# A change to a kernel

A Trainium2 kernel in raw Bass. Each change is traced through the code before it is run; then its result is given, and at the end why.

## The inputs

From the reference program:

~~~python
kernel_name = 'mk_decoder_preln_d1_seqx_r8_b1de40'
~~~

The reference program's inputs, by name, type and shape:

~~~text
x: float32 [4, 256, 256]
ctx_2048: float32 [4, 256, 256]
L0_attn_w_attn: float32 [256, 384]
L0_attn_w_proj: float32 [256, 256]
L0_attn_norm_w: float32 [256]
L0_xattn_q_w: float32 [256, 256]
L0_xattn_q_b: float32 [256]
L0_xattn_k_w: float32 [256, 256]
L0_xattn_k_b: float32 [256]
L0_xattn_v_w: float32 [256, 256]
L0_xattn_v_b: float32 [256]
L0_xattn_k_img_w: float32 [256, 256]
L0_xattn_k_img_b: float32 [256]
L0_xattn_v_img_w: float32 [256, 256]
L0_xattn_v_img_b: float32 [256]
L0_xattn_o_w: float32 [256, 256]
L0_xattn_o_b: float32 [256]
L0_xattn_norm_q_w: float32 [256]
L0_xattn_norm_k_w: float32 [256]
L0_xattn_norm_k_img_w: float32 [256]
L0_ffn_gate_weight: float32 [8, 256]
L0_ffn_gate_up_weights: float32 [8, 352, 256]
L0_ffn_down_weights: float32 [8, 256, 176]
L0_ffn_shared_gate_up: float32 [704, 256]
L0_ffn_shared_down: float32 [256, 352]
~~~

## The kernel

This version passes the check below. Parts that the changes do not touch are left out, as marked.

~~~python
from contextlib import ExitStack
import concourse.bass as bass
from concourse import mybir
ALU = mybir.AluOpType
ACT = mybir.ActivationFunctionType
AX = mybir.AxisListType
F32 = mybir.dt.float32
F32R = mybir.dt.float32r
BF16 = mybir.dt.bfloat16
U32 = mybir.dt.uint32
P = 128
B, S, D = 4, 256, 256
TT = S // P
KC = D // P
NH, HD, NKV = 16, 16, 4
GQ = NH // NKV
QKV = D + 2 * NKV * HD
E, F, FS = 8, 176, 352
FT = E * F + FS
NCH = -(-FT // P)
# ... lines 21 to 27 left out
VW = 32
Q_BIAS, K_BIAS, V_BIAS, O_BIAS, Q_NORM, K_NORM, A_NORM = range(7)
class Signal:
    def __init__(self, sem, per):
        self.sem, self.per = sem, per
    def __call__(self, it, k):
        return self.sem, it * self.per + k
class Ring:
    def __init__(self, banks, ready, uses, wrap=True):
        self.banks, self.ready_sem, self.total = banks, ready, len(uses)
        self.place, last = {}, [None] * len(banks)
        for i, (key, reader) in enumerate(uses):
# ... lines 40 to 42 left out
        for key, reader in uses[:len(banks)]:
            if self.place[key][2] is None and wrap:
                self.place[key][2] = last[self.place[key][1]] + (-1,)
    def bank(self, key):
        return self.banks[self.place[key][1]]
    def ready(self, it, key):
        return self.ready_sem, it * self.total + self.place[key][0] + 1
    def wait_free(self, pe, it, key):
        if self.place[key][2] is None:
            return
        signal, k, *before = self.place[key][2]
        if before:
            if isinstance(it, int) and it == 0:
                return
# ... lines 57 to 70 stand in the diff
    out_v = a["out"].rearrange("b (t p) d -> b p t d", p=P)
    def by_row_chunk(name):
        return a[name].rearrange("(c p) n -> p c n", p=P)
    with ExitStack() as ctx:
        def sb(name, shape, dt=F32):
            return ctx.enter_context(nc.sbuf_tensor(name, shape, dt))
        def sem(name):
            return ctx.enter_context(nc.semaphore(name))
        def sig(name, per):
            return Signal(sem(name), per)
        wqkv = [sb("wqkv_" + s, [P, KC, QKV], F32R) for s in "hl"]
        wp = [sb("wp_" + s, [P, KC, D], F32R) for s in "hl"]
        wq = [sb("wq_" + s, [P, KC, D], F32R) for s in "hl"]
# ... lines 84 to 90 left out
        rows = sb("rows", [P, 7, D])
        rope_c = sb("rope_c", [P, TT, HD])
        rope_s = sb("rope_s", [P, TT, HD])
        ident = sb("ident", [P, P])
# ... lines 95 to 98 left out
        iota_e = sb("iota_e", [P, E])
        neghalf = sb("neghalf", [P, TT])
        eps = sb("eps", [P, 2, TT])
        idle = sb("idle", [P, 1])
        x_in, x1, x2 = (sb(n, [P, TT, D]) for n in ("x_in", "x1", "x2"))
        xn = sb("xn", [P, TT, D])
        xT = [sb("xT_" + s, [P, KC, S], F32R) for s in "hl"]
        fT = [sb("fT_" + s, [P, KC, S], F32R) for s in "hl"]
        ctxT = sb("ctxT", [P, KC, S])
        cT = [sb("cT_" + s, [P, KC, S], F32R) for s in "hl"]
        bn, mv = sb("bn", [P, TT, 6]), sb("mv", [P, TT, 2])
        ve, rstd = sb("ve", [P, TT]), sb("rstd", [P, TT])
        rot, rot2 = (sb(n, [P, TT, (NH + NKV) * HD]) for n in ("rot", "rot2"))
        res = sb("res", [P, TT, D])
# ... lines 113 to 121 left out
        mx = sb("mx", [P, NH, 3])
# ... lines 123 to 130 left out
        cpT = stage[0:3 * E, 0, 2 * S:2 * S + P].bitcast(BF16)
# ... lines 132 to 134 left out
        gt = sb("gt", [P, 6, TT, E])
        gm = sb("gm", [P, 3, TT])
        top, topi, topf = sb("top", [P, TT, 8]), sb("topi", [P, TT, 8], U32), sb("topf", [P, TT, 8])
        cp = sb("cp", [P, TT, 3, E], BF16)
        bank = [ctx.enter_context(nc.psum_tensor(f"bank{i}", [P, 512], F32)) for i in range(8)]
        Y = bank[7]
        w_loaded = [sem("w_loaded0"), sem("w_loaded1")]
        const_loaded, dve_const, pool_const = sem("const_loaded"), sem("dve_const"), sem("pool_const")
# ... lines 143 to 155 stand in the diff
        exp_ready, oT_ready = sig("exp_ready", 2 * NH), sig("oT_ready", 8)
        rden_ready, y_ready, yh_ready, yl_ready = sig("rden_ready", 4), sig("y_ready", 4), sig("yh_ready", 2), sig("yl_ready", 2)
        res_ready, x1_ready, x2_ready = sig("res_ready", 2), sig("x1_ready", 1), sig("x2_ready", 1)
        tanh_ready, fa_ready, fb_ready = (sig(n, NCH) for n in ("tanh_ready", "fa_ready", "fb_ready"))
        fc_ready, cb_ready = sig("fc_ready", NEC), sig("cb_ready", (NEC + 1) // 2)
# ... lines 161 to 174 stand in the diff
                    g_readers[f"{name}{kind}{g}"] = [(signal, k * NH + 4 * g + j + 1) for j in range(4)]
# ... lines 176 to 187 stand in the diff
        FR = Ring([bank[5], bank[6]], sem("f_ready"), f_uses, wrap=False)
# ... lines 189 to 194 left out
        NSMALL = len(pieces)
# ... lines 196 to 199 left out
        for c0 in range(0, NCH - 1, 3):
            c1 = min(c0 + 3, NCH - 1)
# ... lines 202 to 209 stand in the diff
        def staged(n):
# ... lines 211 to 216 left out
        CUT = {"q": (lambda t: heads(rot[:, t, 0:NH * HD]), stack, NH, QPOS),
# ... lines 218 to 222 left out
        def cut_rest(e, engine, which, it):
# ... lines 224 to 227 left out
            for t in range(TT):
                e.wait_ge(*middle_ready[which](it, t + 1))
                engine.tensor_tensor(blocks(which, t)[:, :, lpos], src(t), blocks(which, t)[:, :, mpos][:, :, 0], ALU.subtract)\
# ... lines 231 to 253 stand in the diff
            def load_piece(n):
                if n >= 2:
                    sp.wait_ge(wl_ready, n - 1)
# ... lines 257 to 261 left out
            sp.dma_start(ctxT[:], a["ctxT"][0]).then_inc(ctx_loaded.sem, 16)
            load_piece(1)
            sp.dma_start(rows[:].rearrange("p r d -> p (r d)"), a["rows"].rearrange("r d -> (r d)").partition_broadcast(P)).then_inc(const_loaded, 16)
            for dst, name in ((mask_q, "mask_q"), (mask_k, "mask_k"), (sel_exp, "sel_exp"), (iota_e, "iota_e")):
                sp.dma_start(dst[:], a[name]).then_inc(const_loaded, 16)
            for n in range(2, NPIECE):
                load_piece(n)
# ... lines 269 to 282 stand in the diff
        def _(e):
            A = nc.scalar
            def weight(n):
                e.wait_ge(w_loaded[n % 2], 16 * (n // 2 + 1))
                A.copy(pieces[n][1], staged(n)).then_inc(wh_ready, 1)
# ... lines 288 to 298 stand in the diff
                e.wait_ge(*source_ready)
                for t in range(TT):
                    A.copy(blocks(which, t)[:, :, hpos], src(t).unsqueeze(2).to_broadcast([P, nh, 3, HD])).then_inc(high_ready[which].sem, 1)
                for t in range(TT):
# ... lines 303 to 312 stand in the diff
            def sumsq(st, src, ready):
                r = RMS.index(st)
                def step(it):
                    e.wait_ge(*ready(it))
                    for t in range(TT):
                        ins = A.activation(rot2[:, t, 0:D // 2].bitcast(BF16), src(t), ACT.Square, scale=D ** -0.5, accum_out=ssq[:, r, t:t + 1])
                    ins.then_inc(ssq_ready.sem, 1)
# ... lines 320 to 322 left out
                def step(it, g):
                    for j in range(4):
                        key = (f"{st}{g}", j)
                        n = 4 * g + j + (NH if kind == "x" else 0)
                        e.wait_ge(*T.ready(it, key))
                        groups = max((n - PSLOTS) // 4 + 1, 0)
                        e.wait_ge(O.ready_sem, it * O.total + groups)
                        A.activation(prob[:, n % PSLOTS, 0:width], T.bank(key)[:, 0:width], ACT.Exp, scale=HD ** -0.5)\
                            .then_inc(exp_ready.sem, 1)
                return step
            def place_maxima(k):
                def step(it):
                    e.wait_ge(*nmT_ready(it, k + 1))
                    for r in range(3):
                        e.dma_start(QT[SW + r:SW + r + 1], nmT[r * NH:(r + 1) * NH]).then_inc(nm_placed.sem, 16)
                return step
            def y_high(kind):
                def step(it):
                    key = (kind + "_y", 0)
                    e.wait_ge(*G.ready(it, key))
# ... lines 343 to 349 stand in the diff
                     "self_proj": sumsq("self_proj", lambda t: G.bank(pb)[:, t * D:(t + 1) * D], lambda it: G.ready(it, pb)),
                     "self_nm": place_maxima(0), "x_nm": place_maxima(1), "self_attn": exps("self", S + P), "x_attn": exps("x", 2 * S), "self_y": y_high("self"), "x_y": y_high("x")}
            def ffn(it, n):
                if n < NCH:
                    r = P if CHUNKS[n] < NCH - 1 else FLAST
                    e.wait_ge(*FR.ready(it, ("gu", n)))
# ... lines 356 to 362 stand in the diff
                    j = CHUNKS[n] // 2
                    e.wait_ge(*FR.ready(it, ("cb", j)))
# ... lines 365 to 368 left out
                if 1 <= n <= NCH:
# ... lines 370 to 373 left out
                    if m >= 2:
# ... lines 375 to 381 stand in the diff
            def weight(n):
                e.wait_ge(wh_ready, n + 1)
                L.tensor_tensor(pieces[n][2], staged(n), pieces[n][1], ALU.subtract).then_inc(wl_ready, 1)
            def context_low(it):
                e.wait_ge(*ch_ready(it, 1))
# ... lines 387 to 396 stand in the diff
                def step(it):
                    e.wait_ge(*ssq_ready(it, r + 1))
                    L.tensor_tensor(ms[:, r], ssq[:, r], eps[:, 1], ALU.add).then_inc(ms_ready.sem, 1)
# ... lines 400 to 406 stand in the diff
                    m = n - 1
                    r = P if CHUNKS[m] < NCH - 1 else FLAST
                    e.wait_ge(*ah_ready(it, m + 1))
                    L.tensor_tensor(act_p[1][0:r, m % 2], act[0:r, m % 2], act_p[0][0:r, m % 2], ALU.subtract).then_inc(al_ready.sem, 1)
            L.memset(eps[:, 0], LN_EPS)
            L.memset(eps[:, 1], RMS_EPS)
# ... lines 413 to 426 stand in the diff
                        e.wait_ge(*x_loaded(it, 16))
                    else:
# ... lines 429 to 458 stand in the diff
                    V.tensor_tensor(heads(rot[:, t]), heads(ps[:, 0:n * HD]), rope_c[:, t].unsqueeze(1).to_broadcast([P, n, HD]), ALU.mult)
# ... lines 460 to 466 left out
            def ctx_kv(it):
                for t in range(TT):
                    key = ("ctx_kv", t)
                    e.wait_ge(*G.ready(it, key))
                    ps = G.bank(key)
# ... lines 472 to 477 left out
                def step(it):
                    e.wait_ge(*rms_ready(it, r + 1))
                    for t in range(TT):
                        ins = V.scalar_tensor_tensor(buf[:, t], buf[:, t], rrms[:, r, t:t + 1], rows[:, row], ALU.mult, ALU.mult)
                    ins.then_inc(normed.sem, 1)
                return step
            def evacuate(st, count, dst, ready):
                def step(it):
                    for i in range(count):
                        e.wait_ge(*G.ready(it, (st, i)))
                        out, signal = dst(i)
                        V.tensor_copy(out, G.bank((st, i))[0:SW, :].bitcast(BF16).rearrange("p (h s) -> p h s", s=S)).then_inc(signal.sem, 1)
# ... lines 490 to 506 stand in the diff
                    if kind == "self":
                        V.tensor_copy(nmx[:, 0], mx[:, :, 0])
                        V.tensor_tensor(nmx[:, 1], mx[:, :, 1], mx[:, :, 2], ALU.max).then_inc(nm_step.sem, 1)
# ... lines 510 to 521 left out
                def step(it):
                    key = (kind + "_nm", 0)
                    e.wait_ge(*G.ready(it, key))
                    V.tensor_copy(nmT[:], G.bank(key)[0:3 * NH, 0:S]).then_inc(nmT_ready.sem, 1)
# ... lines 526 to 528 left out
                def step(it, after):
                    for g in ((), (0,), (1,), (2, 3))[after]:
                        e.wait_ge(*O.ready(it, (st, g)))
                        V.tensor_copy(oT[:, g], O.bank((st, g))[:, 0:S]).then_inc(oT_ready.sem, 1)
# ... lines 533 to 547 left out
                def step(it):
                    key = (kind + "_y", 0)
                    e.wait_ge(*yh_ready(it, k + 1))
                    V.tensor_tensor(xT[1][:], two(G.bank(key)[:]), xT[0][:], ALU.subtract).then_inc(yl_ready.sem, 1)
                return step
            def self_proj(it):
# ... lines 554 to 561 left out
                V.tensor_tensor(x1[:], res[:], x_in[:], ALU.add).then_inc(x1_ready.sem, 1)
            def xq(it):
                key = ("xq", 0)
# ... lines 565 to 579 stand in the diff
                     "self_T": evacuate("self_T", 5, lambda i: (QT[0:SW, 4 * i - 4:4 * i], QT_ready) if i else (KT_s[0:SW], KTs_ready), None),
# ... lines 581 to 619 stand in the diff
                    r = P if c < NCH - 1 else FLAST
                    ps = FR.bank(("gu", n))
                    slot = act[0:r, n % 2]
                    if n == 0:
                        e.wait_ge(*FR.ready(it, ("gu", 0)))
                        V.tensor_copy(lgT[FLAST:FLAST + E, :], ps[FLAST:FLAST + E, 0:S]).then_inc(lgT_ready.sem, 1)
                    e.wait_ge(*tanh_ready(it, n + 1))
# ... lines 627 to 641 stand in the diff
            V.memset(QT[SW:P], 0.0)
# ... lines 643 to 646 left out
            e.wait_ge(dve_const, 1)
# ... lines 648 to 654 stand in the diff
                todo = [(c, i, j) for c in chunks for i, j in ((0, 0), (0, 1), (1, 0))]
                for n, (c, i, j) in enumerate(todo):
                    ins = e.matmul(out, lhs[i][0:rows_, c, lcols], rhs[j][0:rows_, c, rcols], start=first and n == 0, stop=n == len(todo) - 1,
                                   skip_group_check=True)
                return ins
            def tile(t):
                return slice(t * P, (t + 1) * P)
# ... lines 662 to 687 stand in the diff
                e.wait_ge(*cl_ready(it, 1))
# ... lines 689 to 692 left out
            def unstack(st, cuts):
                def step(it):
                    i = 0
                    for which in cuts:
                        _, stk, nh, _ = CUT[which]
# ... lines 698 to 721 left out
            def x_max(it, g):
                e.wait_ge(*QT_ready(it, 4 + g + 1))
                e.wait_ge(*KTx_ready(it, g + 1))
                for h in range(4 * g, 4 * g + 4):
# ... lines 726 to 730 left out
                    ins.then_inc(T.ready_sem, 1)
            def attn(kind):
# ... lines 733 to 738 stand in the diff
# ... lines 739 to 785 left out
                def step(it):
                    e.wait_ge(*oT_ready(it, 4 * (k + 1)))
                    for t in range(TT):
                        key = (kind + "_o", t)
                        G.wait_free(e, it, key)
                        for g in range(4):
                            ins = e.transpose(G.bank(key)[:, g * P:(g + 1) * P], oT[:, g, tile(t)], ident[:])
                        ins.then_inc(G.ready_sem, 1)
                return step
            def y_transposed(kind):
                k = 0 if kind == "self" else 1
                def step(it):
                    key = (kind + "_y", 0)
                    G.wait_free(e, it, key)
                    e.wait_ge(*y_ready(it, (k + 1) * TT))
                    for c in range(KC):
                        for t in range(TT):
                            ins = e.transpose(two(G.bank(key)[:])[:, c, tile(t)], xn[:, t, c * P:(c + 1) * P], ident[:])
# ... lines 804 to 817 stand in the diff
                     "self_max": self_max, "x_max": x_max, "self_nm": self_nm, "x_nm": x_nm,
# ... lines 819 to 831 stand in the diff
                    last = c == NCH - 1
                    FR.wait_free(e, it, key)
                    gc, uc = slice(c * P, GW if last else (c + 1) * P), slice(c * P, FT if last else (c + 1) * P)
                    ps = FR.bank(key)
                    product(ps[0:FLAST + E if last else P, 0:S], wg, gc, fT, slice(0, S), range(KC))
                    product(ps[0:FLAST if last else P, S:2 * S], wu, uc, fT, slice(0, S), range(KC)).then_inc(FR.ready_sem, 1)
                if n == 1:
                    e.wait_ge(*lgT_ready(it, 1))
                    FR.wait_free(e, it, ("router", 1))
                    for t in range(TT):
# ... lines 842 to 848 stand in the diff
                        ins = e.transpose(FR.bank(("router", 2))[0:3 * E, 0:P].bitcast(BF16)[:, tile(t)], cp[:, t].rearrange("p r e -> p (r e)"), identb[:])
                    ins.then_inc(FR.ready_sem, 1)
# ... lines 851 to 858 left out
                if n >= LAG:
# ... lines 860 to 864 left out
                    for t in range(TT):
                        for i, (ai, wi) in enumerate(((0, 0), (0, 1), (1, 0))):
                            ins = e.matmul(two(Y[:])[:, t], act_p[ai][0:r, m % 2, tile(t)], wd[wi][0:r, c, :],
# ... lines 868 to 874 stand in the diff
# ... lines 875 to 882 left out
    return {"rope_c": by_tile(np.repeat(cos, 2, axis=1)), "rope_s": by_tile(np.stack([-sin, sin], axis=-1).reshape(S, HD)),
# ... lines 884 to 887 left out
            "iota_e": np.tile(np.arange(E, dtype=np.float32), (P, 1))}
# ... lines 889 to 917 left out
~~~

## The check

Each version is built for the chip and then run in the instruction-level simulator with its race detector on. The run must end, and the outputs must be finite and agree with the reference within bounds. A version can fail by a data race, a semaphore race, a deadlock, NaN or inf, wrong values, a read of memory that it has not written, or a refusal by the build. The simulator fills memory that was never written with NaN and refuses most reads of bytes that still belong to an earlier tile. The race detector takes semaphore waits and drains, with what follows from them, as order. Queue order serves between TensorE's matmuls and transposes, except in the row-tile case below; on another engine it does not order a compute instruction's write after an earlier compute instruction's read, whatever the distance. It also counts as data races, when nothing orders them, two engines on one PSUM bank and 32-partition quadrant, reads included; two matmuls from different row tiles of one tiling mode into one bank and quadrant; and two Pool instructions in which different Q7 cores both read or both write the same 16 partitions, the cores being counted from each operand's start partition. A wait on an engine's compute instruction covers its earlier compute instructions. Most reads of SBUF or PSUM bytes last written under another tensor's name are refused, padding included.

## Change 1, to the kernel above

~~~diff
--- before.py
+++ after.py
@@ -57,14 +57,28 @@
             k -= signal.per
         pe.wait_ge(*signal(it, k))
 LAG = 2
-PLAN = """
-    ctx ln0 F ln0_T F qkv self_split ctx_kv F F self_T ctx_split self_max0 self_max1 F self_max2 self_max3 F
-    self_nm ctx_T F self_attn0 self_attn1 self_attn2 self_attn3 self_o F self_y self_proj ln1 F F ln1_T
-    xq x_split F F x_T x_max0 F x_max1 x_max2 x_max3 x_nm F x_attn0 x_attn1 x_attn2 x_attn3 x_o F x_y F
-    x_proj ln2 ln2_T""".split()
-BODY = [("ffn", PLAN[:i].count("F")) if st == "F" else st for i, st in enumerate(PLAN)]
-assert PLAN.count("F") == NCH + LAG
-ATTN = [st for st in BODY if isinstance(st, str)]
+PLAN = {
+    "tensor": """
+        self_T x_proj- self_max0 ln2_T- self_max1 F self_max2 F self_max3 F self_nm ctx_kv
+        self_attn0 self_attn1 self_attn2 self_attn3 F self_o F self_y self_proj F F ln1_T ctx_T xq F ln0_T+ F x_T
+        x_max0 qkv+ x_max1 F x_max2 x_max3 F x_nm F F x_attn0 x_attn1 F x_attn2 F x_attn3 F x_o x_y""",
+    "vector": """
+        self_T x_proj- ln2s- self_max0 self_max1 ln2n- self_max2 self_max3 ln2_T- self_max4 self_max5 self_max6 self_max7
+        F self_max8 self_max9 self_max10 self_max11 F self_max12 self_max13 self_max14 self_max15 r self_nm F r ctx_kv
+        r r self_attn0 r r r self_attn1 r r r self_attn2 r r r r r self_attn3 F self_o F self_y ctx_split self_proj
+        ln1s F F ln1n ln1_T ctx_T ln0s+ xq F ln0n+ x_split ln0_T+ F x_T
+        x_max0 x_max1 x_max2 x_max3 qkv+ x_max4 x_max5 x_max6 x_max7 F x_max8 x_max9 x_max10 x_max11
+        x_max12 x_max13 x_max14 x_max15 F x_nm F F x_attn0 x_attn1 F x_attn2 F x_attn3 F x_o self_split+ x_y stored-""",
+    "scalar": """
+        ctx_load+ ln2s- ln2_T- F F self_nm F ctx_kv ctx+ self_attn0 self_attn1 self_attn2 self_attn3 F self_y F self_proj
+        ln1s F ctx_split F ln1_T x_load+ ln0s+ xq F x_split ln0_T+ F F F x_nm F F x_attn0 x_attn1 F x_attn2 F x_attn3 F
+        self_split+ x_y"""}
+PLAN = {engine: plan.split() for engine, plan in PLAN.items()}
+PLAN["gpsimd"] = PLAN["scalar"]
+NR = 15
+assert all(plan.count("F") == NCH + LAG for plan in PLAN.values()) and PLAN["vector"].count("r") == NR
+HEAD = ["ln0s", "ln0n", "ctx", "ln0_T", "qkv", "self_split"]
+ATTN = [st for st in PLAN["tensor"] if st[-1] not in "F+-"]
 CHUNKS = [NCH - 1] + list(range(NEC, NCH - 1)) + list(range(NEC))
 def build(nc, a):
     x_v = a["x"].rearrange("b (t p) d -> b p t d", p=P)
@@ -143,13 +157,13 @@
         wh_ready, wl_ready = sem("wh_ready"), sem("wl_ready")
         x_loaded, ctx_loaded = sig("x_loaded", 16), sig("ctx_loaded", 16)
         ch_ready, cl_ready = sig("ch_ready", 1), sig("cl_ready", 1)
-        ln_stats, ln_mv, ln_ve, ln_rstd = (sig(n, 3) for n in ("ln_stats", "ln_mv", "ln_ve", "ln_rstd"))
-        xn_ready, xh_ready, xl_ready = (sig(n, 3) for n in ("xn_ready", "xh_ready", "xl_ready"))
+        ln_stats, ln_mv, ln_ve, ln_rstd, xn_ready, xh_ready, xl_ready = (
+            [sig(f"ln{k}_{n}", 1) for k in range(3)] for n in ("stats", "mv", "ve", "rstd", "xn_ready", "high_ready", "low_ready"))
         rope_parts, rot_ready, v_self, v_ctx = sig("rope_parts", TT), sig("rot_ready", TT), sig("v_self", TT), sig("v_ctx", TT)
         high_ready, rest_ready, middle_ready, low_ready = ({w: sig(f"{w}_{n}_ready", TT) for w in ("q", "k", "ck", "xq")}
                                                            for n in ("high", "rest", "middle", "low"))
         QT_ready, KTs_ready, KTx_ready = sig("QT_ready", 8), sig("KTs_ready", 1), sig("KTx_ready", 4)
-        RMS = [st for st in ATTN if st in ("ctx_kv", "self_proj", "xq")]
+        RMS = ["ctx_kv", "self_proj", "xq"]
         raw_ready, normed = sig("raw_ready", 2), sig("normed", 2)
         ssq_ready, ms_ready, rms_ready = (sig(n, 3) for n in ("ssq_ready", "ms_ready", "rms_ready"))
         head_max, nm_step, nmp_ready, nmT_ready, nm_placed = sig("head_max", 2 * NH), sig("nm_step", 8), sig("nmp_ready", 2), sig("nmT_ready", 2), sig("nm_placed", 96)
@@ -161,14 +175,13 @@
         ah_ready, al_ready, down_done = (sig(n, NCH) for n in ("ah_ready", "al_ready", "down_done"))
         lgT_ready, gate_step, gate_exp = sig("lgT_ready", 1), sig("gate_step", 14), sig("gate_exp", 1)
         cp_ready, cpT_ready, x3_ready, out_done = sig("cp_ready", 1), sig("cpT_ready", 1), sig("x3_ready", 1), sig("out_done", 16)
-        g_readers = {"ln0_T": [(xl_ready, 1)], "ln1_T": [(xl_ready, 2)], "ln2_T": [(xl_ready, 3)],
-                     "qkv": [(v_self, t + 1) for t in range(TT)], "ctx_kv": [(v_ctx, t + 1) for t in range(TT)],
+        g_readers = {"ln1_T": [(xl_ready[1], 1)], "ctx_kv": [(v_ctx, t + 1) for t in range(TT)],
                      "self_T": [(KTs_ready, 1)] + [(QT_ready, i + 1) for i in range(4)],
                      "ctx_T": [(KTx_ready, i + 1) for i in range(4)], "x_T": [(QT_ready, i + 5) for i in range(4)],
                      "self_nm": [(nmT_ready, 1)], "x_nm": [(nmT_ready, 2)],
                      "self_o": [(y_ready, 1), (y_ready, 2)], "x_o": [(y_ready, 3), (y_ready, 4)],
                      "self_y": [(yl_ready, 1)], "x_y": [(yl_ready, 2)],
-                     "self_proj": [(res_ready, 1)], "xq": [(raw_ready, 2)], "x_proj": [(res_ready, 2)]}
+                     "self_proj": [(res_ready, 1)], "xq": [(raw_ready, 2)]}
         for kind, signal in (("_max", head_max), ("_attn", exp_ready)):
             for k, name in enumerate(("self", "x")):
                 for g in range(4):
@@ -176,12 +189,15 @@
         G = T = Ring(bank[0:4], sem("g_ready"), [((st, i), r) for st in ATTN for i, r in enumerate(g_readers.get(st, ()))])
         O = Ring([bank[4]], sem("pv_ready"),
                  [((st, g), (oT_ready, 4 * k + g + 1)) for k, st in enumerate(("self_attn", "x_attn")) for g in range(4)])
+        H = Ring([bank[4]], sem("head_ready"), [(("ln0_T", 0), (xl_ready[0], 1)), (("qkv", 0), (v_self, 1)), (("qkv", 1), (v_self, 2))],
+                 wrap=False)
+        R = Ring([bank[4]], sem("tail_ready"), [(("x_proj", 0), (res_ready, 2)), (("ln2_T", 0), (xl_ready[2], 1))], wrap=False)
         f_uses = []
         for n, c in enumerate(CHUNKS):
             f_uses.append((("gu", n), (fb_ready, n + 1)))
             if n == 1:
                 f_uses.append((("router", 1), (gate_step, 2)))
-            if n == 2:
+            if n == 3:
                 f_uses.append((("router", 2), (cpT_ready, 1)))
             if c < NEC and c % 2 == 0:
                 f_uses.append((("cb", c // 2), (cb_ready, c // 2 + 1)))
@@ -202,8 +218,8 @@
             pieces.append((a["wd"][c0 * P:c1 * P, :].rearrange("(c p) n -> p c n", p=P), wd[0][:, c0:c1], wd[1][:, c0:c1]))
         pieces.append((a["wd"][(NCH - 1) * P:FT, :].unsqueeze(1), wd[0][0:FLAST, NCH - 1:NCH], wd[1][0:FLAST, NCH - 1:NCH]))
         NPIECE = len(pieces)
-        W_AFTER = {"ctx": range(1, 3), "ctx_kv": range(3, NSMALL)}
-        late = ["ctx_split", "self_max3", "self_o", "self_proj", "ln1", "x_split", "x_T", "x_max3", "x_o"]
+        W_AFTER = {"ln0_T": range(1, 3), "self_split": range(3, NSMALL)}
+        late = ["ctx_kv", "self_attn3", "self_y", "self_proj", "ctx_split", "x_split", "x_nm", "x_attn3", "x_y"]
         per = -(-(NPIECE - NSMALL) // len(late))
         for i, st in enumerate(late):
             W_AFTER[st] = range(min(NSMALL + i * per, NPIECE), min(NSMALL + (i + 1) * per, NPIECE))
@@ -231,23 +247,41 @@
                     .then_inc(low_ready[which].sem, 1)
         def two(ap):
             return ap.rearrange("p (c n) -> p c n", c=2)
-        def run(e, it, steps, ffn_steps, attn=True, ffn=True, after=None):
-            for st in BODY:
-                if isinstance(st, tuple):
+        def first(it):
+            return isinstance(it, int) and it == 0
+        def run(plan, it, steps, ffn_steps, attn=True, ffn=True, head=True, after=None):
+            for i, st in enumerate(plan):
+                name = st.rstrip("0123456789+-")
+                if name == "F":
                     if ffn and ffn_steps:
-                        ffn_steps(it - 1, st[1])
+                        ffn_steps(it - 1, plan[:i].count("F"))
+                elif name == "r":
+                    if ffn:
+                        steps["router"](it - 1, plan[:i].count("r"))
+                elif st[-1] == "-":
+                    if ffn and name in steps:
+                        steps[name](it - 1)
+                elif st[-1] == "+":
+                    if attn and head and name in steps:
+                        steps[name](it + 1)
                 elif attn:
                     if st in steps:
                         steps[st](it)
-                    elif st[:-1] in steps:
-                        steps[st[:-1]](it, int(st[-1]))
+                    elif name in steps:
+                        steps[name](it, int(st[len(name):]))
                     if after:
                         after(st)
-        def program(e, steps, ffn_steps, after=None):
-            run(e, 0, steps, ffn_steps, ffn=False, after=after)
-            with e.Fori(1, B) as it:
-                run(e, it, steps, ffn_steps)
-            run(e, B, steps, ffn_steps, attn=False)
+        def program(e, plan, steps, ffn_steps, after=None):
+            for st in HEAD:
+                if st in steps:
+                    steps[st](0)
+                if after:
+                    after(st)
+            run(plan, 0, steps, ffn_steps, ffn=False, after=after)
+            with e.Fori(1, B - 1) as it:
+                run(plan, it, steps, ffn_steps)
+            run(plan, B - 1, steps, ffn_steps, head=False)
+            run(plan, B, steps, ffn_steps, attn=False)
         block = ctx.enter_context(nc.Block())
         @block.sync
         def _(sp):
@@ -269,14 +303,8 @@
             def store(it):
                 sp.wait_ge(*x3_ready(it, 1))
                 sp.dma_start(out_v[it], x2[:]).then_inc(out_done.sem, 16)
-            with sp.Fori(1, B) as it:
-                sp.wait_ge(*x1_ready(it, 0))
-                sp.dma_start(x_in[:], x_v[it]).then_inc(x_loaded.sem, 16)
-                sp.wait_ge(*cl_ready(it, 0))
-                sp.wait_ge(*ch_ready(it, 0))
-                sp.dma_start(ctxT[:], a["ctxT"][it]).then_inc(ctx_loaded.sem, 16)
-                store(it - 1)
-            store(B - 1)
+            with sp.Fori(0, B) as it:
+                store(it)
             sp.wait_ge(*out_done(B, 0))
         NCONST = 9
         @block.scalar
@@ -288,11 +316,19 @@
             def context_high(it):
                 e.wait_ge(*ctx_loaded(it, 16))
                 A.copy(cT[0][:], ctxT[:]).then_inc(ch_ready.sem, 1)
+            def x_load(it):
+                e.wait_ge(*x1_ready(it - 1, 1))
+                e.dma_start(x_in[:], x_v[it]).then_inc(x_loaded.sem, 16)
+            def ctx_load(it):
+                e.wait_ge(*cl_ready(it - 1, 1))
+                e.wait_ge(*ch_ready(it - 1, 1))
+                e.dma_start(ctxT[:], a["ctxT"][it]).then_inc(ctx_loaded.sem, 16)
             def ln(k):
-                def step(it):
-                    e.wait_ge(*G.ready(it, (f"ln{k}_T", 0)))
+                ring = (H, G, R)[k]
+                def step(it):
+                    e.wait_ge(*ring.ready(it, (f"ln{k}_T", 0)))
                     dst = fT[0] if k == 2 else xT[0]
-                    A.copy(dst[:], two(G.bank((f"ln{k}_T", 0))[:])).then_inc(xh_ready.sem, 1)
+                    A.copy(dst[:], two(ring.bank((f"ln{k}_T", 0))[:])).then_inc(xh_ready[k].sem, 1)
                 return step
             def cut(which, it, source_ready):
                 src, _, nh, (hpos, mpos, _) = CUT[which]
@@ -303,10 +339,12 @@
                     e.wait_ge(*rest_ready[which](it, t + 1))
                     A.copy(blocks(which, t)[:, :, mpos], src(t).unsqueeze(2).to_broadcast([P, nh, 2, HD])).then_inc(middle_ready[which].sem, 1)
             def self_split(it):
+                if not first(it):
+                    e.wait_ge(*G.ready(it - 1, ("x_o", 1)))
                 cut("q", it, rot_ready(it, TT))
                 cut("k", it, rot_ready(it, TT))
             def ctx_split(it):
-                e.wait_ge(*G.ready(it, ("self_T", 4)))
+                e.wait_ge(*G.ready(it, ("self_o", 1)))
                 cut("ck", it, normed(it, 1))
             def x_split(it):
                 cut("xq", it, normed(it, 2))
@@ -343,7 +381,7 @@
                     A.copy(xT[0][:], two(G.bank(key)[:])).then_inc(yh_ready.sem, 1)
                 return step
             pb = ("self_proj", 0)
-            steps = {"ctx": context_high, "ln0_T": ln(0), "ln1_T": ln(1), "ln2_T": ln(2), "self_split": self_split,
+            steps = {"x_load": x_load, "ctx_load": ctx_load, "ctx": context_high, "ln0_T": ln(0), "ln1_T": ln(1), "ln2_T": ln(2), "self_split": self_split,
                      "ctx_split": ctx_split, "x_split": x_split,
                      "ctx_kv": sumsq("ctx_kv", lambda t: kn[:, t], lambda it: raw_ready(it, 1)),
                      "xq": sumsq("xq", lambda t: res[:, t], lambda it: raw_ready(it, 2)),
@@ -356,7 +394,7 @@
                     if n >= 2:
                         e.wait_ge(*al_ready(it, n - 1))
                     A.activation(act[0:r, n % 2], FR.bank(("gu", n))[0:r, 0:S], ACT.Tanh, scale=0.5).then_inc(tanh_ready.sem, 1)
-                if n == 1:
+                if n == 2:
                     e.wait_ge(*gate_step(it, 2))
                     A.activation(gt[:, 1], gt[:, 0], ACT.Exp).then_inc(gate_exp.sem, 1)
                 if n < NCH and CHUNKS[n] < NEC and CHUNKS[n] % 2 == 0:
@@ -375,7 +413,7 @@
                         e.wait_ge(*down_done(it, m - 1))
                     A.copy(act_p[0][0:r, m % 2], act[0:r, m % 2]).then_inc(ah_ready.sem, 1)
             weight(0)
-            program(e, steps, ffn, lambda st: [weight(n) for n in W_AFTER.get(st, ())])
+            program(e, PLAN["scalar"], steps, ffn, lambda st: [weight(n) for n in W_AFTER.get(st, ())])
         @block.gpsimd
         def _(e):
             L = nc.gpsimd
@@ -387,10 +425,10 @@
                 L.tensor_tensor(cT[1][:], ctxT[:], cT[0][:], ALU.subtract).then_inc(cl_ready.sem, 1)
             def ln(k):
                 def step(it):
-                    e.wait_ge(*ln_mv(it, k + 1))
-                    L.tensor_tensor(ve[:], mv[:, :, 1], eps[:, 0], ALU.add).then_inc(ln_ve.sem, 1)
-                    e.wait_ge(*ln_ve(it, k + 1))
-                    L.tensor_tensor(rstd[:], ve[:], neghalf[:], ALU.pow).then_inc(ln_rstd.sem, 1)
+                    e.wait_ge(*ln_mv[k](it, 1))
+                    L.tensor_tensor(ve[:], mv[:, :, 1], eps[:, 0], ALU.add).then_inc(ln_ve[k].sem, 1)
+                    e.wait_ge(*ln_ve[k](it, 1))
+                    L.tensor_tensor(rstd[:], ve[:], neghalf[:], ALU.pow).then_inc(ln_rstd[k].sem, 1)
                 return step
             def rms(st):
                 r = RMS.index(st)
@@ -400,7 +438,7 @@
                     e.wait_ge(*ms_ready(it, r + 1))
                     L.tensor_tensor(rrms[:, r], ms[:, r], neghalf[:], ALU.pow).then_inc(rms_ready.sem, 1)
                 return step
-            steps = {"ctx": context_low, "ln0": ln(0), "ln1": ln(1), "ln2": ln(2),
+            steps = {"ctx": context_low, "ln0s": ln(0), "ln1s": ln(1), "ln2s": ln(2),
                      "self_split": lambda it: cut_rest(e, L, "k", it), "ctx_split": lambda it: cut_rest(e, L, "ck", it), "ctx_kv": rms("ctx_kv"), "self_proj": rms("self_proj"), "xq": rms("xq")}
             def ffn(it, n):
                 if 1 <= n <= NCH:
@@ -413,14 +451,14 @@
             L.memset(neghalf[:], -0.5).then_inc(pool_const, 1)
             e.wait_ge(pool_const, 1)
             weight(0)
-            program(e, steps, ffn, lambda st: [weight(n) for n in W_AFTER.get(st, ())])
+            program(e, PLAN["gpsimd"], steps, ffn, lambda st: [weight(n) for n in W_AFTER.get(st, ())])
         @block.vector
         def _(e):
             V = nc.vector
             def carry(signal, count):
                 e.wait_ge(signal, count)
                 V.memset(idle[:], 0.0)
-            def ln(k):
+            def ln_stats_of(k):
                 src = (x_in, x1, x2)[k]
                 def step(it):
                     if k == 0:
@@ -429,30 +467,35 @@
                         e.wait_ge(*(x1_ready, x2_ready)[k - 1](it, 1))
                     for t in range(TT):
                         ins = V.bn_stats(bn[:, t], src[:, t])
-                    ins.then_inc(ln_stats.sem, 1)
-                    carry(*ln_stats(it, k + 1))
+                    ins.then_inc(ln_stats[k].sem, 1)
+                    carry(*ln_stats[k](it, 1))
                     for t in range(TT):
                         ins = V.bn_aggr(mv[:, t], bn[:, t])
-                    ins.then_inc(ln_mv.sem, 1)
-                    e.wait_ge(*ln_rstd(it, k + 1))
+                    ins.then_inc(ln_mv[k].sem, 1)
+                return step
+            def ln(k):
+                src = (x_in, x1, x2)[k]
+                def step(it):
+                    e.wait_ge(*ln_rstd[k](it, 1))
                     for t in range(TT):
                         ins = V.tensor_scalar(xn[:, t], src[:, t], mv[:, t, 0:1], rstd[:, t:t + 1], ALU.subtract, ALU.mult)
-                    ins.then_inc(xn_ready.sem, 1)
+                    ins.then_inc(xn_ready[k].sem, 1)
                 return step
             def ln_low(k):
+                ring = (H, G, R)[k]
                 def step(it):
                     key = (f"ln{k}_T", 0)
-                    e.wait_ge(*xh_ready(it, k + 1))
+                    e.wait_ge(*xh_ready[k](it, 1))
                     hl = fT if k == 2 else xT
-                    V.tensor_tensor(hl[1][:], two(G.bank(key)[:]), hl[0][:], ALU.subtract).then_inc(xl_ready.sem, 1)
+                    V.tensor_tensor(hl[1][:], two(ring.bank(key)[:]), hl[0][:], ALU.subtract).then_inc(xl_ready[k].sem, 1)
                 return step
             def qkv(it):
                 pair = lambda ap, n: ap.rearrange("p (h c j) -> p h c j", c=HD // 2, j=2)
                 n = NH + NKV
                 for t in range(TT):
                     key = ("qkv", t)
-                    e.wait_ge(*G.ready(it, key))
-                    ps = G.bank(key)
+                    e.wait_ge(*H.ready(it, key))
+                    ps = H.bank(key)
                     qk = pair(ps[:, 0:n * HD], n)
                     cs = rope_c[:, t].rearrange("p (c j) -> p c j", j=2)
                     sn = rope_s[:, t].rearrange("p (c j) -> p c j", j=2)
@@ -490,17 +533,16 @@
                 return step
             def row_max(kind):
                 st = kind + "_max"
-                def step(it, g):
-                    for h in range(4 * g, 4 * g + 4):
-                        key = (f"{st}{g}", h % 4)
-                        e.wait_ge(*T.ready(it, key))
-                        ps = T.bank(key)
-                        if kind == "self":
-                            ins = V.tensor_reduce(mx[:, h], ps[:, 0:3 * P].rearrange("p (b k) -> p b k", k=P), AX.X, ALU.max)
-                        else:
-                            ins = V.tensor_reduce(mx[:, h, 0:TT], two(ps[:]), AX.X, ALU.max)
-                        ins.then_inc(head_max.sem, 1)
-                    if g < 3:
+                def step(it, h):
+                    key = (f"{st}{h // 4}", h % 4)
+                    e.wait_ge(*T.ready(it, key))
+                    ps = T.bank(key)
+                    if kind == "self":
+                        ins = V.tensor_reduce(mx[:, h], ps[:, 0:3 * P].rearrange("p (b k) -> p b k", k=P), AX.X, ALU.max)
+                    else:
+                        ins = V.tensor_reduce(mx[:, h, 0:TT], two(ps[:]), AX.X, ALU.max)
+                    ins.then_inc(head_max.sem, 1)
+                    if h < NH - 1:
                         return
                     k = 0 if kind == "self" else 1
                     e.wait_ge(*head_max(it, (k + 1) * NH))
@@ -565,15 +607,17 @@
                 e.wait_ge(*G.ready(it, key))
                 V.tensor_tensor(res[:], two(G.bank(key)[:]), rows[:, Q_BIAS].unsqueeze(1).to_broadcast([P, TT, D]), ALU.add)\
                     .then_inc(raw_ready.sem, 1)
+            def stored(it):
+                carry(*out_done(it, 16))
             def x_proj(it):
                 key = ("x_proj", 0)
-                e.wait_ge(*G.ready(it, key))
-                V.tensor_tensor(res[:], two(G.bank(key)[:]), rows[:, O_BIAS].unsqueeze(1).to_broadcast([P, TT, D]), ALU.add)\
+                e.wait_ge(*R.ready(it, key))
+                V.tensor_tensor(res[:], two(R.bank(key)[:]), rows[:, O_BIAS].unsqueeze(1).to_broadcast([P, TT, D]), ALU.add)\
                     .then_inc(res_ready.sem, 1)
                 e.wait_ge(*res_ready(it, 2))
-                e.wait_ge(*out_done(it, 0)) if not isinstance(it, int) else None
                 V.tensor_tensor(x2[:], res[:], x1[:], ALU.add).then_inc(x2_ready.sem, 1)
-            steps = {"ln0": ln(0), "ln1": ln(1), "ln2": ln(2), "ln0_T": ln_low(0), "ln1_T": ln_low(1), "ln2_T": ln_low(2),
+            steps = {"ln0s": ln_stats_of(0), "ln1s": ln_stats_of(1), "ln2s": ln_stats_of(2), "ln0n": ln(0), "ln1n": ln(1), "ln2n": ln(2),
+                     "ln0_T": ln_low(0), "ln1_T": ln_low(1), "ln2_T": ln_low(2),
                      "self_nm": nm_out("self"), "x_nm": nm_out("x"), "self_y": y_low("self"), "x_y": y_low("x"),
                      "qkv": qkv, "ctx_kv": ctx_kv, "ctx_split": norm("ctx_kv", kn, K_NORM), "self_split": lambda it: cut_rest(e, V, "q", it),
                      "x_split": lambda it: (norm("xq", res, Q_NORM)(it), cut_rest(e, V, "xq", it)),
@@ -581,39 +625,53 @@
                      "ctx_T": evacuate("ctx_T", 4, lambda i: (KT_x[0:SW, 4 * i:4 * i + 4], KTx_ready), None),
                      "x_T": evacuate("x_T", 4, lambda i: (QT[0:SW, 4 * i:4 * i + 4], QT_ready), None),
                      "self_max": row_max("self"), "x_max": row_max("x"), "self_attn": attn("self"), "x_attn": attn("x"),
-                     "self_o": out_tokens("self"), "x_o": out_tokens("x"), "self_proj": self_proj, "xq": xq, "x_proj": x_proj}
-            def router(it):
+                     "self_o": out_tokens("self"), "x_o": out_tokens("x"), "self_proj": self_proj, "xq": xq, "x_proj": x_proj, "stored": stored}
+            def router(it, k):
                 lg = FR.bank(("router", 1))[:, 0:TT * E].rearrange("p (t e) -> p t e", e=E)
                 wide = lambda ap: ap.unsqueeze(2).to_broadcast([P, TT, E])
-                k = [0]
-                def after(ins):
-                    ins.then_inc(gate_step.sem, 1)
-                    k[0] += 1
-                    carry(*gate_step(it, k[0]))
-                e.wait_ge(*FR.ready(it, ("router", 1)))
-                after(V.tensor_reduce(gm[:, 0], lg, AX.X, ALU.max))
-                after(V.tensor_tensor(gt[:, 0], lg, wide(gm[:, 0]), ALU.subtract))
-                e.wait_ge(*gate_exp(it, 1))
-                after(V.tensor_reduce(gm[:, 1], gt[:, 1], AX.X, ALU.add))
-                after(V.reciprocal(gm[:, 2], gm[:, 1]))
-                after(V.tensor_tensor(gt[:, 2], gt[:, 1], wide(gm[:, 2]), ALU.mult))
-                for t in range(TT):
-                    ins = V.max(top[:, t], gt[:, 2, t])
-                after(ins)
-                for t in range(TT):
-                    ins = V.max_index(topi[:, t], top[:, t], gt[:, 2, t])
-                after(ins)
-                after(V.tensor_copy(topf[:], topi[:]))
-                for j in range(2):
-                    ins = V.tensor_tensor(gt[:, 3 + j], iota_e[:].unsqueeze(1).to_broadcast([P, TT, E]),
-                                          topf[:, :, j:j + 1].to_broadcast([P, TT, E]), ALU.is_equal)
-                after(ins)
-                after(V.tensor_tensor(gt[:, 3], gt[:, 3], gt[:, 4], ALU.add))
-                after(V.tensor_tensor(gt[:, 5], gt[:, 3], gt[:, 2], ALU.mult))
-                after(V.tensor_copy(cp[:, :, 0], gt[:, 5]))
-                after(V.tensor_tensor(gt[:, 4], gt[:, 5], cp[:, :, 0], ALU.subtract))
-                after(V.tensor_copy(cp[:, :, 1], gt[:, 4]))
-                V.tensor_tensor(cp[:, :, 2], gt[:, 4], cp[:, :, 1], ALU.subtract).then_inc(cp_ready.sem, 1)
+                if k == 0:
+                    e.wait_ge(*FR.ready(it, ("router", 1)))
+                elif k in (5, 6):
+                    carry(*gate_step(it, k))
+                else:
+                    e.wait_ge(*gate_step(it, k))
+                if k == 0:
+                    ins = V.tensor_reduce(gm[:, 0], lg, AX.X, ALU.max)
+                elif k == 1:
+                    ins = V.tensor_tensor(gt[:, 0], lg, wide(gm[:, 0]), ALU.subtract)
+                elif k == 2:
+                    e.wait_ge(*gate_exp(it, 1))
+                    ins = V.tensor_reduce(gm[:, 1], gt[:, 1], AX.X, ALU.add)
+                elif k == 3:
+                    ins = V.reciprocal(gm[:, 2], gm[:, 1])
+                elif k == 4:
+                    ins = V.tensor_tensor(gt[:, 2], gt[:, 1], wide(gm[:, 2]), ALU.mult)
+                elif k == 5:
+                    for t in range(TT):
+                        ins = V.max(top[:, t], gt[:, 2, t])
+                elif k == 6:
+                    for t in range(TT):
+                        ins = V.max_index(topi[:, t], top[:, t], gt[:, 2, t])
+                elif k == 7:
+                    ins = V.tensor_copy(topf[:], topi[:])
+                elif k == 8:
+                    for j in range(2):
+                        ins = V.tensor_tensor(gt[:, 3 + j], iota_e[:].unsqueeze(1).to_broadcast([P, TT, E]),
+                                              topf[:, :, j:j + 1].to_broadcast([P, TT, E]), ALU.is_equal)
+                elif k == 9:
+                    ins = V.tensor_tensor(gt[:, 3], gt[:, 3], gt[:, 4], ALU.add)
+                elif k == 10:
+                    ins = V.tensor_tensor(gt[:, 5], gt[:, 3], gt[:, 2], ALU.mult)
+                elif k == 11:
+                    ins = V.tensor_copy(cp[:, :, 0], gt[:, 5])
+                elif k == 12:
+                    ins = V.tensor_tensor(gt[:, 4], gt[:, 5], cp[:, :, 0], ALU.subtract)
+                elif k == 13:
+                    ins = V.tensor_copy(cp[:, :, 1], gt[:, 4])
+                else:
+                    ins = V.tensor_tensor(cp[:, :, 2], gt[:, 4], cp[:, :, 1], ALU.subtract)
+                ins.then_inc(gate_step.sem if k < NR - 1 else cp_ready.sem, 1)
+            steps["router"] = router
             def ffn(it, n):
                 if n < NCH:
                     c = CHUNKS[n]
@@ -627,15 +685,13 @@
                     V.scalar_tensor_tensor(slot, slot, 1.0, ps[0:r, 0:S], ALU.add, ALU.mult).then_inc(fa_ready.sem, 1)
                     e.wait_ge(*fa_ready(it, n + 1))
                     V.scalar_tensor_tensor(slot, slot, 0.5, ps[0:r, S:2 * S], ALU.mult, ALU.mult).then_inc(fb_ready.sem, 1)
+                    if n == 3:
+                        e.wait_ge(*FR.ready(it, ("router", 2)))
+                        V.tensor_copy(cpT, FR.bank(("router", 2))[0:3 * E, 0:P].bitcast(BF16)).then_inc(cpT_ready.sem, 1)
                     if c < NEC:
                         e.wait_ge(*cb_ready(it, c // 2 + 1))
                         e.wait_ge(*fb_ready(it, n + 1))
                         V.tensor_tensor(slot, slot, cb[:, c // 2 % 2, c % 2 * S:(c % 2 + 1) * S], ALU.mult).then_inc(fc_ready.sem, 1)
-                if n == 1:
-                    router(it)
-                if n == 2:
-                    e.wait_ge(*FR.ready(it, ("router", 2)))
-                    V.tensor_copy(cpT, FR.bank(("router", 2))[0:3 * E, 0:P].bitcast(BF16)).then_inc(cpT_ready.sem, 1)
                 if n == NCH + LAG - 1:
                     e.wait_ge(*down_done(it, NCH))
                     V.tensor_tensor(x2[:], two(Y[:]), x2[:], ALU.add).then_inc(x3_ready.sem, 1)
@@ -648,7 +704,7 @@
             V.memset(V_s[:, :, :, HD:HD + 1], 1.0)
             V.memset(V_x[:, :, :, HD:HD + 1], 1.0).then_inc(dve_const, 1)
             e.wait_ge(const_loaded, 16 * NCONST)
-            program(e, steps, ffn)
+            program(e, PLAN["vector"], steps, ffn)
         @block.tensor
         def _(e):
             def product(out, lhs, lcols, rhs, rcols, chunks, first=True, rows_=P):
@@ -662,26 +718,32 @@
             def weights(it, n):
                 if isinstance(it, int) and it == 0:
                     e.wait_ge(wl_ready, n)
+            def values_bank_free(it):
+                if not first(it):
+                    e.wait_ge(*oT_ready(it - 1, 4))
             def ln(k):
+                ring = (H, G, R)[k]
                 def step(it):
                     key = (f"ln{k}_T", 0)
-                    e.wait_ge(*xn_ready(it, k + 1))
+                    e.wait_ge(*xn_ready[k](it, 1))
+                    if k == 0:
+                        values_bank_free(it)
                     if k == 0 and isinstance(it, int) and it == 0:
                         e.wait_ge(const_loaded, 16 * NCONST)
-                    G.wait_free(e, it, key)
+                    ring.wait_free(e, it, key)
                     for c in range(KC):
                         for t in range(TT):
-                            ins = e.transpose(two(G.bank(key)[:])[:, c, tile(t)], xn[:, t, c * P:(c + 1) * P], ident[:])
-                    ins.then_inc(G.ready_sem, 1)
+                            ins = e.transpose(two(ring.bank(key)[:])[:, c, tile(t)], xn[:, t, c * P:(c + 1) * P], ident[:])
+                    ins.then_inc(ring.ready_sem, 1)
                 return step
             def qkv(it):
                 weights(it, 1)
-                e.wait_ge(*xh_ready(it, 1))
-                e.wait_ge(*xl_ready(it, 1))
+                e.wait_ge(*xh_ready[0](it, 1))
+                e.wait_ge(*xl_ready[0](it, 1))
                 for t in range(TT):
                     key = ("qkv", t)
-                    G.wait_free(e, it, key)
-                    product(G.bank(key)[:, 0:QKV], xT, tile(t), wqkv, slice(0, QKV), range(KC)).then_inc(G.ready_sem, 1)
+                    H.wait_free(e, it, key)
+                    product(H.bank(key)[:, 0:QKV], xT, tile(t), wqkv, slice(0, QKV), range(KC)).then_inc(H.ready_sem, 1)
             def ctx_kv(it):
                 weights(it, 3)
                 e.wait_ge(*ch_ready(it, 1))
@@ -733,6 +795,10 @@
                 st = kind + "_attn"
                 k = 0 if kind == "self" else 1
                 def values(it, g):
+                    if kind == "self" and g == 0 and not first(it):
+                        e.wait_ge(*xl_ready[2](it - 1, 1))
+                    if kind == "x" and g == 0 and not (isinstance(it, int) and it == B - 1):
+                        e.wait_ge(*v_self(it + 1, TT))
                     O.wait_free(e, it, (st, g))
                     out = O.bank((st, g))
                     for kt in range(TT):
@@ -804,14 +870,18 @@
                     ins.then_inc(G.ready_sem, 1)
                 return step
             def project(st, lhs, rhs, n, waits):
-                def step(it):
+                ring = R if st == "x_proj" else G
+                def step(it):
+                    if st == "x_proj":
+                        e.wait_ge(wl_ready, n)
+                        e.wait_ge(*oT_ready(it, 8))
                     weights(it, n)
                     for w, k in waits:
                         e.wait_ge(*w(it, k))
-                    G.wait_free(e, it, (st, 0))
-                    for t in range(TT):
-                        ins = product(two(G.bank((st, 0))[:])[:, t], lhs, tile(t), rhs, slice(0, D), range(KC))
-                    ins.then_inc(G.ready_sem, 1)
+                    ring.wait_free(e, it, (st, 0))
+                    for t in range(TT):
+                        ins = product(two(ring.bank((st, 0))[:])[:, t], lhs, tile(t), rhs, slice(0, D), range(KC))
+                    ins.then_inc(ring.ready_sem, 1)
                 return step
             (self_nm, self_attn), (x_nm, x_attn) = attn("self"), attn("x")
             steps = {"ln0_T": ln(0), "ln1_T": ln(1), "ln2_T": ln(2), "qkv": qkv, "ctx_kv": ctx_kv, "self_T": unstack("self_T", ("k", "q")), "ctx_T": unstack("ctx_T", ("ck",)), "x_T": unstack("x_T", ("xq",)),
@@ -819,13 +889,13 @@
                      "self_attn": self_attn, "x_attn": x_attn, "self_o": to_tokens("self"), "x_o": to_tokens("x"),
                      "self_y": y_transposed("self"), "x_y": y_transposed("x"),
                      "self_proj": project("self_proj", xT, wp, 4, [(yh_ready, 1), (yl_ready, 1)]),
-                     "xq": project("xq", xT, wq, 5, [(xh_ready, 2), (xl_ready, 2)]),
+                     "xq": project("xq", xT, wq, 5, [(xh_ready[1], 1), (xl_ready[1], 1)]),
                      "x_proj": project("x_proj", xT, wo, 6, [(yh_ready, 2), (yl_ready, 2)])}
             def ffn(it, n):
                 if n == 0:
                     e.wait_ge(wl_ready, NPIECE)
-                    e.wait_ge(*xh_ready(it, 3))
-                    e.wait_ge(*xl_ready(it, 3))
+                    e.wait_ge(*xh_ready[2](it, 1))
+                    e.wait_ge(*xl_ready[2](it, 1))
                 if n < NCH:
                     c = CHUNKS[n]
                     key = ("gu", n)
@@ -842,7 +912,7 @@
                         ins = e.matmul(FR.bank(("router", 1))[:, t * E:(t + 1) * E], lgT[FLAST:FLAST + E, tile(t)],
                                        ident[FLAST:FLAST + E, FLAST:FLAST + E], start=True, stop=True, skip_group_check=True)
                     ins.then_inc(FR.ready_sem, 1)
-                if n == 2:
+                if n == 3:
                     e.wait_ge(*cp_ready(it, 1))
                     FR.wait_free(e, it, ("router", 2))
                     for t in range(TT):
@@ -868,7 +938,7 @@
                                            start=m == 0 and t == 0 and i == 0, stop=m == NCH - 1 and i == 2, skip_group_check=True)
                     ins.then_inc(down_done.sem, 1)
             e.wait_ge(dve_const, 2)
-            program(e, steps, ffn)
+            program(e, PLAN["tensor"], steps, ffn)
 _OUT = ((B, S, D), "float32")
 def _constants(np):
     p = np.arange(P)
~~~

### Trace

1. Hunks in order.
 - `PLAN` becomes one list per engine, plus `HEAD` and `ATTN`. The LN semaphores are split per LN.
 - `g_readers` drops ln0_T, ln2_T, qkv and x_proj. Rings `H` and `R` are added on bank[4], beside `O`.
 - router 2 moves from n==2 to n==3, and `W_AFTER`/`late` change.
 - `run`/`program` gain "+" (batch it+1), "-" (batch it-1) and "r" items.
 - sync keeps only the stores. scalar gains `x_load` and `ctx_load`, and gate exp moves to n==2.
 - vector splits LN into statistics and normalise, gives `row_max` one head per call and `router` one step per call, and gains `stored`.
 - tensor gains bank[4] guards and an extra wait in x_proj.

2. Counts. FT = 8*176+352 = 1760, so NCH = 14 and 16 F are needed. The tensor list has F0-F2 by self_max3, F3 after self_attn3, F4 after self_o, F5-F6 after self_proj, F7 after xq, F8 after ln0_T+, F9 and F10 in x_max, F11-F12 after x_nm, and F13-F15 in x_attn: 16. The vector "r" items are 1+1+2+3+3+5 = 15 = `NR`. `gate_step` has per 14: k=0..13 increment it and k=14 increments `cp_ready`. Counts agree.

3. Trips. `HEAD` runs batch 0's ln0, ctx, qkv and self_split. `run(0)` does its attention and heads batch 1. Fori covers 1..2, heading 2..3 and finishing 0..1. `run(B-1)` has `head=False` and finishes batch 2. `run(B, attn=False)` finishes batch 3. Every "+" and "-" step runs once per batch.

4. Can bank[4] be hit by two users?
 - H: ln0_T+ calls `values_bank_free(it+1)`, which waits `oT_ready(it, 4)`, so self_attn's last group is evacuated. qkv t=0 waits `xl_ready[0]`, which follows scalar's read through `xh_ready[0]`; qkv t=1 waits v_self 1.
 - O again: x group 0 waits `v_self(it + 1, TT)`, skipped only at B-1, where no head ran.
 - R: x_proj waits `oT_ready(it, 8)`, and ln2_T waits res_ready 2.
 - O again: self group 0 waits `xl_ready[2](it - 1, 1)`.
 This closes, given that v_self follows the rope reads of the bank; those lines are left out, and the old g_readers relied on the same signal.

5. LN scratch. Queue order on vector does not order a write after a read, so is bn/mv rewritten unguarded? ln0s+ follows ln1_T on vector, which waits `xh_ready[1]`. That follows tensor's transposes, which waited `xn_ready[1]`, the increment on ln1n's last instruction. The same chain separates ln2 from ln0 and ln1 from ln2. ve and rstd on gpsimd are rewritten only after a later `ln_mv[k]`, which vector raises after its earlier rstd reads. Closed.

6. xn and xT. ln0n+ writes xn after the ln1_T transposes. x_o writes it after vector passed ln0_T+. ln2n- writes it after x_y was transposed, through yh_ready. xT takes ln0's halves only after `H.ready`, and tensor issued xq before that transpose. x_y overwrites xT after qkv+, guarded by `G.ready`. x_proj- reads xT before self_y of the next batch. Closed.

7. Loads. `x_load(it+1)` waits `x1_ready(it, 1)`, after the last x_in read. `ctx_load(it+1)` waits cl_ready and ch_ready of batch it, so ctxT is free. ctx+ on scalar follows its ctx_kv, which waits `raw_ready`; vector waited for the G entries of ctx_kv, so cT is free. The exact raw_ready line is left out. gpsimd then waits ch_ready. Each DMA's completion is awaited at +16 before the next on that semaphore is issued.

8. The x2 chain. The old `out_done` wait in x_proj is removed. Does `stored-` replace it? In trip it, vector ends with a wait on `out_done(it-1, 16)`, and x_proj- of the next trip writes x2 afterwards. sync's store waits x3_ready, raised in vector's F15 before `stored-`. No cycle arises. x1 is rewritten only after vector waited x2_ready, in ln2s-.

9. rot and rot2. qkv+ writes both during x_max. Scalar's scratch write to rot2 for xq precedes rms_ready 3, which vector awaited in x_split. The next scratch use waits raw_ready, after vector's rope reads. Batch it's cuts of rot finished before self_T. V_s is rewritten after `H.ready`, behind self_attn on tensor. Closed.

10. The stack. self_split waits `G.ready(it-1, ("x_o", 1))` and ctx_split waits self_o 1, which points to storage shared with oT; its declaration is left out. x_split is behind ctx_T's evacuation by vector, through normed. The guards are in the right places on the printed lines.

11. FR ring. NEC = 11, CHUNKS = 13, 11, 12, 0, ... Uses: gu0 b5, gu1 b6, router1 b5, gu2 b6, gu3 b5, router2 b6, cb0 b5. The tensor code issues router2 after gu3 at n==3, matching. gu3 waits gate_step 2, which is r1, before self_attn. router2 waits cp_ready, which is r14, ahead of vector's self_attn3. Vector at F3 does fb, then cpT, then waits for cb. With `wrap=False`, the next gu0 is protected by the waits on `xh_ready[2]` and `xl_ready[2]`, raised after all earlier F work. Closed.

12. Router steps. Each k≥1 waits gate_step k, including the plain waits in place of carry. Scalar's exp at F2 follows its tanh, so vector's F2 passes, then r1, then the exp, then r2. gt, gm and cp are rewritten next batch only after later waits covered their readers. No cycle.

13. Deadlock in the tight places.
 - F4: vector self_o raises y_ready, tensor runs F4 and self_y, scalar does self_y then F4's tanh, then vector F4 passes. Tensor F4's down step needs al_ready 3, from scalar and gpsimd F3.
 - F6: scalar ctx_split needs only gpsimd's rest.
 - x_split: vector needs scalar's x_split, which is behind F7, whose copy needs vector F6.
 - qkv+: tensor has x_max0 before it, and vector takes heads 0-3 before its own qkv.
 - x_proj-: tensor runs it after self_T, as vector does.
 All advance.

14. Weights. Each `late` name occurs without a sign in the scalar list, which gpsimd shares, so both engines run all pieces in batch 0. tensor waits wl_ready 3 at ctx_kv, with pieces 1-2 after ln0_T in `HEAD`. x_proj now runs at it=1, where `weights` would skip, and the explicit `e.wait_ge(wl_ready, n)` covers it.

15. Weighing. No fault was met. The riskiest new access is bank[4] shared by O, H and R across batches, closed by `values_bank_free`, `v_self(it + 1, TT)`, `oT_ready(it, 8)` and `xl_ready[2](it - 1, 1)`. The remaining doubt lies in aliases declared on unseen lines. The forecast is a pass.

Verdict before the run: it passes the check (chance of passing: 80 in 100).

### Result

The version passed the check.

## Why change 1 passed

A near version failed with a data race:

~~~text
RaceCondition: Single-core race (core 0)
WRITE(x2) without proper synchronization with prior op READ(x2) that updates out_done to 16, but this WRITE only waited on out_done >= 0. The prior op is SDMA packets on HWDGE queue of SP (qSPDynamicHW) engines 0,1,2,3,4,5,6,7,8,9,10,11,12,13,14,15 (#31 on engine 0).
Prior Instruction I-113 :  SP DMACopy out=[dt.float32@out_0_set:R[SP_tmp_111][[256, 128], [32768, 2], [1, 256]], R64[SP_bcreg1_lo:SP_bcreg1_hi]] in=[dt.float32@x2_set:[[512, 128], [256, 2], [1, 256]], R64[SP_bcreg1_lo:SP_bcreg1_hi]] queue=qSPDynamicHW mode=Copy oob_is_err=True cce_op=AluOpType.bypass single_packet=False ant_dge_precooked=True  update:S[out_done]+=16
[cut]
~~~

From that version to this one:

~~~diff
--- before.py
+++ after.py
@@ -69,5 +69,5 @@
         ln1s F F ln1n ln1_T ctx_T ln0s+ xq F ln0n+ x_split ln0_T+ F x_T
         x_max0 x_max1 x_max2 x_max3 qkv+ x_max4 x_max5 x_max6 x_max7 F x_max8 x_max9 x_max10 x_max11
-        x_max12 x_max13 x_max14 x_max15 F x_nm F F x_attn0 x_attn1 F x_attn2 F x_attn3 F x_o self_split+ x_y""",
+        x_max12 x_max13 x_max14 x_max15 F x_nm F F x_attn0 x_attn1 F x_attn2 F x_attn3 F x_o self_split+ x_y stored-""",
     "scalar": """
         ctx_load+ ln2s- ln2_T- F F self_nm F ctx_kv ctx+ self_attn0 self_attn1 self_attn2 self_attn3 F self_y F self_proj
@@ -608,4 +608,6 @@
                 V.tensor_tensor(res[:], two(G.bank(key)[:]), rows[:, Q_BIAS].unsqueeze(1).to_broadcast([P, TT, D]), ALU.add)\
                     .then_inc(raw_ready.sem, 1)
+            def stored(it):
+                carry(*out_done(it, 16))
             def x_proj(it):
                 key = ("x_proj", 0)
@@ -624,5 +626,5 @@
                      "x_T": evacuate("x_T", 4, lambda i: (QT[0:SW, 4 * i:4 * i + 4], QT_ready), None),
                      "self_max": row_max("self"), "x_max": row_max("x"), "self_attn": attn("self"), "x_attn": attn("x"),
-                     "self_o": out_tokens("self"), "x_o": out_tokens("x"), "self_proj": self_proj, "xq": xq, "x_proj": x_proj}
+                     "self_o": out_tokens("self"), "x_o": out_tokens("x"), "self_proj": self_proj, "xq": xq, "x_proj": x_proj, "stored": stored}
             def router(it, k):
                 lg = FR.bank(("router", 1))[:, 0:TT * E].rearrange("p (t e) -> p t e", e=E)
~~~

Removing the `out_done` wait from `x_proj` was the easiest place to break. In trip it, `x_proj` runs for batch it-1 and overwrites `x2`, which sync's store of batch it-2 reads. `stored-` takes over: at the end of the previous trip, `carry(*out_done(it, 16))`, called for batch it-2, waits for (it-2)*16+16, which is every store up to it-2. The first `x_proj-`, in trip 1, has no earlier store to fear.

The near version has neither `stored` nor its plan entry, so no wait stands between the store and the later writes. The message names exactly that: a WRITE of `x2` that "only waited on out_done >= 0" against the SP DMACopy that reads `x2`. It does not name the writer; likely it is the `tensor_tensor` in `x_proj`. The before kernel was protected by `e.wait_ge(*out_done(it, 0))` in `x_proj`.

The deciding rule is in the message and in the Trainium skill's DMA page: a DMA is sure to have finished with its bytes once its full semaphore increment has arrived, and in the near version neither a wait for it nor anything else ordered vector's write of `x2` after sync's store.

The other new sharing, bank[4] among `O`, `H` and `R`, is held by `values_bank_free`, `v_self(it + 1, TT)`, `oT_ready(it, 8)` and `xl_ready[2](it - 1, 1)`.

The trace in hindsight. The forecast was right. Step 8 decided it: it found the removed wait and the `stored-` that replaces it, though step 15 ranked bank[4] as the riskier place.

Step 3 is false in "Every "+" and "-" step runs once per batch": `ctx_load+` and `x_load+` run for batches 1 to 3 only, and sync loads `a["ctxT"][0]`. For the same reason step 1 is false in "sync keeps only the stores": that holds for its `Fori` loop only, and the loads before the loop stay on sync. Step 13 is false in "scalar ctx_split needs only gpsimd's rest": it also waits for `G.ready` of self_o 1 and for `normed(it, 1)` from vector.

Steps 4, 7, 9 and 10 rested partly on left-out lines; the pass settles their doubts about aliases and `raw_ready` for the checker, not for a chip.

To carry over. When a software-pipelining change moves a buffer's write into a later trip and drops its wait on an outgoing DMA, find the wait on the full completion count that now precedes the write, and work out its value for the first, a middle and the last trip.
